# GpSimd start-up constants reordered, and the tile iota built in two parts

A Trainium2 kernel in raw Bass, reviewed for correctness before it was run.

## The reference

~~~python
import numpy as np
import jax
import jax.numpy as jnp
def _softmax(x, axis=-1):
    return jax.nn.softmax(x, axis=axis)
def _gelu(x):
    return jax.nn.gelu(x, approximate=True)
def _silu(x):
    return jax.nn.silu(x)
def _sigmoid(x):
    return jax.nn.sigmoid(x)
def _layernorm(x, axis=-1, eps=1e-05):
    m = jnp.mean(x, axis=axis, keepdims=True)
    v = jnp.var(x, axis=axis, keepdims=True)
    return (x - m) / jnp.sqrt(v + eps)
def _scatter_add(tgt, idx, src, axis=0):
    return tgt.at[idx].add(src)
def _segment_sum(src, seg, n):
    return jax.ops.segment_sum(src, seg, n)
kernel_name = 'mk_gnn_preln_d1_gnn_r32_d2c505'
def setup_inputs(seed: int=0):
    np.random.seed(seed)
    _w = jnp.asarray
    def _rec_inputs():
        import jax
        import jax.numpy as jnp
        _gk = jax.random.key(seed)
        x = -0.0003713 + 1 * jax.random.normal(jax.random.fold_in(_gk, 1), (50000, 128), jnp.float32)
        src = jax.random.randint(jax.random.fold_in(_gk, 2), (25000,), 0, 50000, jnp.int32)
        dst = jnp.minimum((50000 * jax.random.uniform(jax.random.fold_in(_gk, 3), (25000,)) ** 2.0).astype(jnp.int32), 49999)
        _o = jnp.argsort(dst, stable=True)
        src = src[_o]
        dst = dst[_o]
        edge_attr_128 = 5.93493e-05 + 1.00006 * jax.random.normal(jax.random.fold_in(_gk, 11), (25000, 128), jnp.float32)
        return (x, src, dst, edge_attr_128)
    x, src, dst, edge_attr_128 = _rec_inputs()
    def _L0_gnn_setup():
        import jax, jax.numpy as jnp
        import numpy as np
        N_NODES = 3125
        N_EDGES = 18750
        D = 128
        H = 256
        LN_EPS = 1e-05
        key = jax.random.key(seed)
        ks = jax.random.split(key, 8)
        x = jax.random.normal(ks[0], (N_NODES, D), dtype=jnp.float32)
        edge_index = jax.random.randint(ks[1], (2, N_EDGES), 0, N_NODES, dtype=jnp.int64)
        edge_attr = jax.random.normal(ks[2], (N_EDGES, D), dtype=jnp.float32)
        s1 = 1.0 / np.sqrt(H)
        s2 = 1.0 / np.sqrt(H)
        W1 = jax.random.uniform(ks[3], (H, H), jnp.float32, -s1, s1)
        b1 = jax.random.uniform(ks[4], (H,), jnp.float32, -s1, s1)
        W2 = jax.random.uniform(ks[5], (H, D), jnp.float32, -s2, s2)
        b2 = jax.random.uniform(ks[6], (D,), jnp.float32, -s2, s2)
        ln_gamma = jnp.ones((D,), jnp.float32)
        ln_beta = jnp.zeros((D,), jnp.float32)
        return {'x': x, 'edge_index': edge_index, 'edge_attr': edge_attr, 'W1': W1, 'b1': b1, 'W2': W2, 'b2': b2, 'ln_gamma': ln_gamma, 'ln_beta': ln_beta}
    _L0_gnn_all = _L0_gnn_setup()
    _L0_gnn_in = {k: v for k, v in _L0_gnn_all.items() if k in ('W1', 'b1', 'W2', 'b2', 'ln_gamma', 'ln_beta')}
    del _L0_gnn_all
    return {'x': x, 'src': src, 'dst': dst, 'edge_attr_128': edge_attr_128, 'L0_gnn_W1': _L0_gnn_in['W1'], 'L0_gnn_b1': _L0_gnn_in['b1'], 'L0_gnn_W2': _L0_gnn_in['W2'], 'L0_gnn_b2': _L0_gnn_in['b2'], 'L0_gnn_ln_gamma': _L0_gnn_in['ln_gamma'], 'L0_gnn_ln_beta': _L0_gnn_in['ln_beta']}
def reference(x, src, dst, edge_attr_128, L0_gnn_W1, L0_gnn_b1, L0_gnn_W2, L0_gnn_b2, L0_gnn_ln_gamma, L0_gnn_ln_beta):
    import jax
    import jax.numpy as jnp
    def _L0_gnn_ref(x, edge_index, edge_attr, W1, b1, W2, b2, ln_gamma, ln_beta):
        import jax, jax.numpy as jnp
        import numpy as np
        N_NODES = 3125
        N_EDGES = 18750
        D = 128
        H = 256
        LN_EPS = 1e-05
        i = edge_index[0]
        agg = jax.ops.segment_sum(edge_attr, i, num_segments=x.shape[0])
        h = jnp.concatenate([x, agg], axis=-1)
        h = jax.nn.silu(h @ W1 + b1)
        h = h @ W2 + b2
        mu = jnp.mean(h, axis=-1, keepdims=True)
        var = jnp.mean(jnp.square(h - mu), axis=-1, keepdims=True)
        h = (h - mu) * jax.lax.rsqrt(var + LN_EPS) * ln_gamma + ln_beta
        return h + x
    edge_index = jnp.stack([src, dst])
    h = jnp.maximum(_layernorm(x, axis=-1), 0.0)
    x = x + _L0_gnn_ref(h, edge_index, edge_attr_128, L0_gnn_W1, L0_gnn_b1, L0_gnn_W2, L0_gnn_b2, L0_gnn_ln_gamma, L0_gnn_ln_beta)
    return x
_drawn_inputs = setup_inputs
def setup_inputs(seed=0):
    import zlib
    import numpy as np
    out = dict(_drawn_inputs(seed))
    spreads = {'L0_gnn_ln_gamma': (1.0, 0.2), 'L0_gnn_ln_beta': (0.0, 0.1)}
    factors = {}
    for name, (base, spread) in spreads.items():
        noise = np.random.default_rng([zlib.crc32(name.encode()), seed]).standard_normal(out[name].shape)
        drawn = base * np.exp(spread * noise) if base else spread * noise
        out[name] = jnp.asarray(drawn.astype(out[name].dtype))
    for name, factor in factors.items():
        out[name] = (out[name] * factor).astype(out[name].dtype)
    return out
~~~

## The kernel before

This version passed the check below.

Parts that the change does not touch are left out, as marked.

~~~python
import math
from contextlib import ExitStack
import concourse.bass as bass
from concourse import mybir
F32 = mybir.dt.float32
F32R = mybir.dt.float32r
F16 = mybir.dt.float16
BF16 = mybir.dt.bfloat16
I32 = mybir.dt.int32
U32 = mybir.dt.uint32
ALU = mybir.AluOpType
ACT = mybir.ActivationFunctionType
P = 128
TILES = 8
HALF = TILES // 2
BLOCK = P * TILES
RING = 3
X_RING = 6
X_AHEAD = 5
POWERS_LAG = 4
EPS = 1e-5
STREAMS = 4
PAIRS = 2
CAP = P // PAIRS
BIG = 128.0
SORTED = 8
UNROLL = 40
LAG_SLOT = 3
LAG_TABLE = 4 * STREAMS
WINDOW_SPREAD = 4.0
WINDOW_MARGIN = 10.0
RAMP = 3
RSQRT_SEED = 0x5F3759DF
CUBIC = 0.375 ** 0.5
OUTSIDE = (1 << 16) - 1
COLUMN_BITS = 8
class Item:
# ... lines 38 to 45 left out
    def group(self, size, factor=1, more=0):
        return factor * (self.n // size) + more
    def exists(self, count):
        return 0 <= self.n < count
    def is_number(self, n):
        return self.n == n
class Block(Item):
# ... lines 53 to 67 left out
def gnn_layer(nc, x, src, edge_attr, W1, b1, W2, b2, gamma, beta, out):
    nodes, D = x.shape
    edges = edge_attr.shape[0]
    H = W1.shape[1]
    assert D == P and H == 2 * P and nodes % TILES == 0
    NB = -(-nodes // BLOCK)
    LAST_ROWS = (nodes - (NB - 1) * BLOCK) // TILES
    LAST_PARTS = [rows for rows in (slice(0, LAST_ROWS // 16 * 16), slice(LAST_ROWS // 16 * 16, LAST_ROWS))
                  if rows.start < rows.stop]
    NT = NB * TILES
    EC = next(n for n in range(-(-edges // P), edges + 1) if edges % n == 0 and n % SORTED == 0)
    FULL = edges // EC
    FIRST_BLOCKS = 3
    SMALLS = 11
    STATISTICS_AT = {1: (0,), 2: (1,), 3: (2,), 4: (3,), 5: (4,), 6: (5,), 8: (6,), 9: (7,)}
    LAST_SMALLS = 9
    assert FULL % 16 and 16 < FULL < P and EC < 1 << COLUMN_BITS and nodes <= OUTSIDE < 1 << 16
    assert EC % UNROLL == 0 and UNROLL % STREAMS == 0 and NT <= 512 and SORTED % STREAMS == 0
    def window(n):
        middle = (n + 0.5) / EC
        reach = WINDOW_SPREAD * math.sqrt(middle * (1.0 - middle) / EC) + WINDOW_MARGIN / EC
        first = max(0.0, 1.0 - middle - reach) * nodes
        final = min(1.0, 1.0 - middle + reach) * (nodes - 1)
        return slice(int(first) // BLOCK * TILES, (int(final) // BLOCK + 1) * TILES)
    GROUPS = EC // STREAMS
    def common(g):
        near = [window(n) for n in range(g * STREAMS, (g + 1) * STREAMS)]
        return slice(min(w.start for w in near), max(w.stop for w in near))
    WINDOWS = [common(g) for g in range(GROUPS)]
    WIDEST = max(w.stop - w.start for w in WINDOWS)
    SORTS = [slice(0, SORTED)] + [slice(n, n + 2 * SORTED) for n in range(SORTED, EC, 2 * SORTED)]
    assert SORTS[-1].stop == EC
    GROUP = max(n for n in range(1, 129) if edges % n == 0)
    with ExitStack() as ctx:
        def sb(name, shape, dt):
            return ctx.enter_context(nc.sbuf_tensor(name, shape, dt))
        def psum(name, shape, dt=F32):
            return ctx.enter_context(nc.psum_tensor(name, shape, dt))
        def sem(name):
            return ctx.enter_context(nc.semaphore(name))
        spill = nc.dram_tensor("spill", (NB * BLOCK, D), F32, kind="Internal").ap()
        ident = sb("ident", [P, P], F32)
        ident16 = sb("ident16", [P, P], F16)
        swap16 = sb("swap16", [P, P], F16)
        before = sb("before", [P, P], F16)
        others = sb("others", [P, P], F16)
        zeros16 = sb("zeros16", [P, P], F16)
        iota_tile = sb("iota_tile", [P, NT, STREAMS], F16)
        iota_slot = sb("iota_slot", [P, CAP, STREAMS], F16)
        own_row = sb("own_row", [P, 1], F32)
        iota_node = sb("iota_node", [P, P], F32)
        own_node = sb("own_node", [P, NT], F32)
        own_slot = sb("own_slot", [P, 1], F32)
        neg_big = sb("neg_big", [P, 1], F32)
        cap = sb("cap", [P, 1], F32)
        warm = sb("warm", [P, 1], F32)
        srci = sb("srci", [P, EC], I32)
        column_no = sb("column_no", [P, EC], I32)
        keys = sb("keys", [P, EC], F32)
        top = sb("top", [P, EC], F32)
# ... lines 128 to 140 left out
        junk_rank = sb("junk_rank", [P, STREAMS, WIDEST], BF16)
        junk_excess = sb("junk_excess", [P, PAIRS, NT], BF16)
        counts_last = sb("counts_last", [P, PAIRS, NT], F16)
        total = sb("total", [P, PAIRS, NT], F16)
        excess = sb("excess", [P, PAIRS], F32)
        words = sb("words", [P, PAIRS, NT], F16)
        word_i = [sb(f"word_i{w}", [P, NT], I32) for w in range(2)]
        edge_column = sb("edge_column", [P, NT], I32)
        edge_row = sb("edge_row", [P, NT], I32)
        part_low = sb("part_low", [P, NT], I32)
        part_high = sb("part_high", [P, NT], I32)
        edge_f = sb("edge_f", [P, NT], F32)
        empty = sb("empty", [P, NT], F32)
        own_part = sb("own_part", [P, NT], F32)
        slot_edge = sb("slot_edge", [P, NT], U32)
        slot_node = sb("slot_node", [P, NT], F32)
        first_part = sb("first_part", [P, HALF], F32)
        first_edge = sb("first_edge", [P, HALF], U32)
# ... lines 159 to 175 left out
        X = [sb(f"X{j}", [P, TILES, D], F32) for j in range(X_RING)]
        H0 = [sb(f"H0{j}", [P, TILES, D], F32) for j in range(RING)]
        R = [sb(f"R{j}", [P, TILES, D], F32) for j in range(RING)]
        G = [sb(f"G{j}", [P, TILES, D], F32) for j in range(RING)]
        HOT = [sb(f"HOT{j}", [P, TILES, P], F32) for j in range(RING)]
        hi = [sb(f"hi{c}", [P, 2, HALF * P], F32R) for c in range(2)]
        lo = [sb(f"lo{c}", [P, 2, HALF * P], F32R) for c in range(2)]
        S = [sb(f"S{c}", [P, 2, HALF * P], F32) for c in range(2)]
        T = [sb(f"T{c}", [P, HALF, D], F32) for c in range(2)]
        stats = [sb(f"stat{i}", [P, TILES, 6], F32) for i in range(2)]
        msum = sb("msum", [P, TILES], F32)
        mdif = sb("mdif", [P, TILES], F32)
        m2 = sb("m2", [P, TILES], F32)
        mdd = sb("mdd", [P, TILES], F32)
        var = sb("var", [P, 2 * TILES], F32)
        guess = [sb(f"guess{i}", [P, 2 * TILES], F32) for i in range(2)]
        guess_sq = sb("guess_sq", [P, 2 * TILES], F32)
        guess_off = sb("guess_off", [P, 2 * TILES], F32)
        rstd = [sb(f"rstd{j}", [P, 2 * TILES], F32) for j in range(POWERS_LAG)]
        shift = [sb(f"shift{j}", [P, TILES], F32) for j in range(RING)]
        meansq = [sb(f"meansq{j}", [P, TILES], F32) for j in range(RING)]
        junk_sq = sb("junk_sq", [P, 2, TILES, D], BF16)
        za = psum("za", [P, 2, HALF * P])
        pre = [psum(f"pre{m}", [P, 512]) for m in range(2)]
        y = [psum(f"y{i}", [P, 512]) for i in range(4)]
        table, slot_word = y[0:2], y[2:4]
        counts = [pre[0][:], pre[1][:], za[:, 0, :], za[:, 1, :]]
        src_loaded, weights_loaded = sem("src_loaded"), sem("weights_loaded")
        src_filled, slots_iota, late_const = sem("src_filled"), sem("slots_iota"), sem("late_const")
        pool_const, dve_const = sem("pool_const"), sem("dve_const")
        before_made, zeros_made = sem("before_made"), sem("zeros_made")
        dve_step, sort_step = sem("dve_step"), sem("sort_step")
        unpacked, fields_made, words_ready = sem("unpacked"), sem("fields_made"), sem("words_ready")
        w1h_ready, w1l_ready, means_ready, w2c_ready = sem("w1h_ready"), sem("w1l_ready"), sem("means_ready"), sem("w2c_ready")
        gather_zeroed = sem("gather_zeroed")
        ranks_copied = sem("ranks_copied")
        tile_hot, slot_step, slot_hot = sem("tile_hot"), sem("slot_step"), sem("slot_hot")
        counted, ranked, slot_free = sem("counted"), sem("ranked"), sem("slot_free")
        totals_done, excess_known = sem("totals_done"), sem("excess_known")
        counts_done, counts_copied = sem("counts_done"), sem("counts_copied")
        words_copied, words_placed = [sem(f"words_copied{i}") for i in range(PAIRS)], sem("words_placed")
        spill_known, slots_ready = sem("spill_known"), sem("slots_ready")
        pool_step = sem("pool_step")
        spill_zeroed, spill_added = sem("spill_zeroed"), sem("spill_added")
        x_loaded = [sem(f"x_loaded{j}") for j in range(X_RING)]
        stored = [sem(f"stored{j}") for j in range(RING)]
        gathered = [[sem(f"gathered{j}{c}") for c in range(2)] for j in range(RING)]
        bn_done, small, powers_done = sem("bn_done"), sem("small"), sem("powers_done")
        h0_done, turn_done, hot_done, agg_done = sem("h0_done"), sem("turn_done"), sem("hot_done"), sem("agg_done")
        hi_done, lo_done = sem("hi_done"), sem("lo_done")
        pre_done, silu_done, y_done = sem("pre_done"), sem("silu_done"), sem("y_done")
        squares_done, biased = sem("squares_done"), sem("biased")
        xb_done, r_done, t_done, out_done = sem("xb_done"), sem("r_done"), sem("t_done"), sem("out_done")
        first_ready, words_read, tried = sem("first_ready"), sem("words_read"), sem("tried")
# ... lines 230 to 239 left out
        def tiles_near(column):
            return WINDOWS[column.group(STREAMS)]
        def width(column):
            return slice(0, tiles_near(column).stop - tiles_near(column).start)
        def place(column):
            return column.ring(UNROLL) // STREAMS
        last = Block(NB - 1)
        def rows_of(b):
            return LAST_ROWS if b.is_number(NB - 1) else P
        last_y = [y[2 * last.ring(2) + 1][:, 0:D], za[:, 0, 0:D], za[:, 1, 0:D], pre[0][:, 0:D]]
        block = ctx.enter_context(nc.Block())
        @block.sync
        def _(sp):
# ... lines 253 to 257 left out
            sp.dma_start(b1c[:], b1.rearrange("(k p) -> p k", p=P),
                         allow_slow_non_contiguous=True).then_inc(weights_loaded, 16)
            sp.dma_start(gammas[:], gamma.partition_broadcast(P)).then_inc(weights_loaded, 16)
            sp.dma_start(betas[:], beta.partition_broadcast(P)).then_inc(weights_loaded, 16)
            sp.dma_start(b2f[:], b2.partition_broadcast(P)).then_inc(weights_loaded, 16)
            def load(b):
                at_least(sp, h0_done, b.half(0, 1, 2 - 2 * X_RING))
                at_least(sp, xb_done, b.number(1, 1 - X_RING))
                rows = LAST_ROWS if b.is_number(NB - 1) else P
                sp.dma_start(X[b.xj][0:rows], x[bass.ds(b.number(BLOCK), rows * TILES), :]
                             .rearrange("(p t) d -> p t d", t=TILES)).then_inc(x_loaded[b.xj], 16)
            def store(b):
                at_least(sp, out_done, b.half(0, 1, 2))
                rows = LAST_ROWS if b.is_number(NB - 1) else P
                sp.dma_start(out[bass.ds(b.number(BLOCK), rows * TILES), :]
                             .rearrange("(p t) d -> p t d", t=TILES), R[b.j][0:rows]).then_inc(stored[b.j], 16)
            for n in range(X_AHEAD):
                load(Block(n))
            def step(b):
                if b.plus(X_AHEAD).exists(NB):
                    load(b.plus(X_AHEAD))
                if not b.is_number(0) and not b.is_number(1):
                    store(b.plus(-2))
            run_blocks(step)
            store(Block(NB - 2))
            to = out[(NB - 1) * BLOCK:nodes, :].rearrange("(p t) d -> p t d", t=TILES)
            for c in range(2):
                s = slice(c * HALF, (c + 1) * HALF)
                sp.wait_ge(last_out, (c + 1) * HALF)
                for rows in LAST_PARTS:
                    sp.dma_start(to[rows, s, :], R[last.j][rows, s, :]).then_inc(stored[last.j], 16)
            for j in range(RING):
                sp.wait_ge(stored[j], 16 * (len(range(j, NB, RING)) + (j == last.j) * (2 * len(LAST_PARTS) - 1)))
        @block.gpsimd
        def _(pool):
            nc.gpsimd.memset(srci[:], OUTSIDE).then_inc(src_filled, 1)
            nc.gpsimd.memset(ident[:], 0.0).then_inc(pool_step, 1)
            nc.gpsimd.memset(before[:], 1.0).then_inc(pool_step, 1)
            pool.wait_ge(pool_step, 2)
            nc.gpsimd.affine_select(out=ident[:], in_=ident[:], compare_op=ALU.not_equal, fill=1.0, base=0,
                                    pattern=[[-1, P]], channel_multiplier=1).then_inc(pool_step, 1)
            nc.gpsimd.affine_select(out=before[:], in_=before[:], compare_op=ALU.is_gt, fill=0.0, base=0,
                                    pattern=[[1, P]], channel_multiplier=-1).then_inc(pool_step, 1)
            pool.wait_ge(pool_step, 4)
            nc.gpsimd.affine_select(out=before[:], in_=before[:], compare_op=ALU.not_equal, fill=BIG, base=0,
                                    pattern=[[-1, P]], channel_multiplier=1).then_inc(before_made, 1)
            small_iota = dict(allow_small_or_imprecise_dtypes=True)
            nc.gpsimd.iota(column_no[:], [[1, EC]], base=1, channel_multiplier=0)
            nc.gpsimd.iota(own_row[:], [[1, 1]], base=0, channel_multiplier=1, **small_iota)
            done = nc.gpsimd.iota(iota_tile[:], [[1, NT], [0, STREAMS]], base=0, channel_multiplier=0, **small_iota)
            done.then_inc(pool_const, 1)
            nc.gpsimd.iota(iota_slot[:, :, 0:PAIRS], [[1, CAP], [0, PAIRS]], base=0, channel_multiplier=0, **small_iota)
            nc.gpsimd.iota(iota_slot[:, :, PAIRS:STREAMS], [[-1, CAP], [0, STREAMS - PAIRS]], base=CAP - 1,
                           channel_multiplier=0, **small_iota).then_inc(slots_iota, 1)
            pool.wait_ge(tile_hot, 1)
            nc.gpsimd.tensor_copy(ident16[:], ident[:])
            nc.gpsimd.tensor_copy(swap16[:, 0:CAP], ident[:, CAP:P])
            nc.gpsimd.tensor_copy(swap16[:, CAP:P], ident[:, 0:CAP])
            nc.gpsimd.iota(iota_node[:], [[1, P]], base=0, channel_multiplier=0, **small_iota)
            nc.gpsimd.iota(own_slot[:], [[1, 1]], base=0, channel_multiplier=1, **small_iota)
            done = nc.gpsimd.iota(own_node[:], [[BLOCK, NB], [1, TILES]], base=0, channel_multiplier=TILES, **small_iota)
            done.then_inc(late_const, 1)
            def add_up_spill():
                pool.wait_ge(late_const, 1)
                rows_zeroed = P * TILES
                with pool.Fori(0, NB) as n:
                    pool.dma_start(spill[bass.ds(n * rows_zeroed, rows_zeroed), :]
                                   .rearrange("(p t) d -> p t d", t=TILES), G[RING - 1][:]).then_inc(spill_zeroed, 16)
                pool.wait_ge(spill_zeroed, 16 * NB)
                with pool.Fori(0, edges // GROUP) as g:
                    first = pool.snap(g * GROUP)
                    with pool.Fori(0, GROUP) as i:
                        node = pool.value_load(src[bass.ds(first + i, 1)].rearrange("(a b) -> a b", a=1),
                                               min_val=0, max_val=nodes - 1)
                        pool.dma_start(spill[bass.ds(node, 1), :], edge_attr[bass.ds(first + i, 1), :],
# ... lines 333 to 337 left out
            def pace(b, c, k):
                if c == 0 and k == 0:
                    at_least(pool, lo_done, b.half(1, 1, 1))
                elif c == 0 and k == 1:
                    at_least(pool, t_done, b.plus(-2).half(0, 1, 1))
                elif c == 0 and k == 2:
                    at_least(pool, out_done, b.plus(-2).half(0, 1, 1))
                elif c == 0:
# ... lines 346 to 354 left out
            def gather(b, c, source, limit, pacer=None, signal=None):
                if b.is_number(FIRST_BLOCKS) and c == 0:
                    pool.wait_ge(slots_ready, 2)
                at_least(pool, agg_done, b.half(0, 1, 2 - 2 * RING))
                for t in range(c * HALF, (c + 1) * HALF):
                    if pacer is not None:
                        pace(pacer, c, t - c * HALF)
                    nc.gpsimd.indirect_dma_start(
                        G[b.j][:, t, :], None, source,
                        bass.IndirectOffsetOnAxis(ap=slot_edge[:, bass.ds(b.number(TILES, t), 1)], axis=0),
                        bounds_check=limit, oob_is_err=False).then_inc(signal or gathered[b.j][c], 16)
            def gather_first(limit):
                for t in range(HALF):
                    nc.gpsimd.indirect_dma_start(
                        G[0][:, t, :], None, edge_attr,
                        bass.IndirectOffsetOnAxis(ap=first_edge[:, bass.ds(t, 1)], axis=0),
# ... lines 371 to 381 left out
            edge_limit = pool.to_reg(edges - 1)
            nc.gpsimd.memset(no_edge[:], 0).then_inc(pool_step, 1)
            pool.wait_ge(pool_step, 5)
            nc.gpsimd.indirect_dma_start(
# ... lines 386 to 407 left out
        def _(act):
            act.wait_ge(dve_const, 1)
            nc.scalar.activation(warm[:], neg_big[:], ACT.Silu)
            act.wait_ge(zeros_made, 1)
# ... lines 412 to 421 left out
            act.wait_ge(counts_done, 1)
            nc.scalar.copy(counts_last[:], za[:, :, 0:NT]).then_inc(counts_copied, 1)
            def excess_of(s):
                act.wait_ge(totals_done, s + 1)
# ... lines 426 to 428 left out
            act.wait_ge(slot_free, EC + UNROLL)
            nc.scalar.copy(words[:, 1, :], table[1][:, 0:NT]).then_inc(words_copied[1], 1)
            excess_of(1)
            act.wait_ge(weights_loaded, 16 * 6)
# ... lines 433 to 516 left out
        def _(pe):
# ... lines 518 to 526 left out
            add = dict(start=False, stop=True, skip_group_check=True)
            pe.wait_ge(dve_const, 2)
            def column_step(column):
                early, late = column.plus(-STREAMS), column.plus(-LAG_TABLE)
# ... lines 531 to 550 left out
            for w in range(2):
# ... lines 552 to 555 left out
                done.then_inc(words_placed, 1)
            def keep_busy(count):
                for i in range(count):
                    nc.tensor.matmul(pre[i % 2][:].rearrange("p (t d) -> p t d", d=D), zeros16[:],
# ... lines 560 to 569 left out
            def sum_edges(b, c):
# ... lines 571 to 574 left out
                else:
                    pe.wait_ge(gathered[b.j][c], 16 * HALF * (b.lap(1, 1) - (b.j == 0 and c == 0)))
                pe.wait_ge(hot_done, b.number(1, 1))
                for t in range(HALF):
# ... lines 579 to 583 left out
            def layer1(b, c):
# ... lines 585 to 588 left out
                for m in range(2):
                    at_least(pe, silu_done, b.half(c, 2, m - 1))
                    cols = slice(m * P, (m + 1) * P)
                    for k in range(2):
                        nc.tensor.matmul(pre[m][:, w], w1h[:, k, cols], hi[c][:, k, w], start=(k == 0), stop=False)
# ... lines 594 to 599 left out
            def zero_last():
                for w in range(2):
                    done = nc.tensor.matmul(last_y[1 + w], zeros16[:], zeros16[:], start=True, stop=True)
                done.then_inc(za_zeroed, 1)
            def layer2(b, c):
                places = [y[2 * b.ring(2) + c][:, t * D:(t + 1) * D] for t in range(HALF)]
                if b.is_number(NB - 1) and c:
                    places = last_y
                r = rows_of(b)
                if b.is_number(0) and c == 0:
                    pe.wait_ge(w2c_ready, 1)
                pe.wait_ge(biased, b.half(c, 1, 1))
                pe.wait_ge(silu_done, b.half(c, 2, 2))
                for t in range(HALF):
                    for m in range(2):
                        done = nc.tensor.matmul(places[t][0:r], S[c][:, m, t * r:(t + 1) * r],
                                                w2c[:, m, :], start=False, stop=True, skip_group_check=True)
                    if b.is_number(NB - 1) and c:
                        done.then_inc(y_tile, 1)
                if not b.is_number(NB - 1) or not c:
                    done.then_inc(y_done, 1)
            pe.wait_ge(totals_done, 2)
# ... lines 622 to 626 left out
            def step(b):
                for c in range(2):
# ... lines 629 to 637 left out
                    else:
                        layer1(b, c)
                        if b.is_number(NB - 1) and c:
                            zero_last()
                        if b.half(c) > RAMP and c:
                            layer2(b, 0)
                        elif b.half(c) > RAMP:
                            layer2(b.plus(-1), 1)
            run_blocks(step)
            layer2(Block(NB - 1), 1)
        @block.vector
        def _(dve):
            steps = [0]
            def link(instruction):
                steps[0] += 1
                instruction.then_inc(dve_step, 1)
                dve.wait_ge(dve_step, steps[0])
            nc.vector.memset(cap[:], float(CAP))
            nc.vector.memset(neg_big[:], -BIG).then_inc(dve_const, 1)
            nc.vector.memset(zeros16[:], 0.0).then_inc(zeros_made, 1)
            for j in range(RING):
                nc.vector.memset(meansq[j][:], 1.0)
            dve.wait_ge(before_made, 1)
            nc.vector.tensor_scalar(out=others[:], in0=before[:], scalar1=-1.0, scalar2=1.0,
                                    op0=ALU.mult, op1=ALU.add).then_inc(dve_const, 1)
            shr, shl, band = ALU.logical_shift_right, ALU.logical_shift_left, ALU.bitwise_and
            dve.wait_ge(pool_const, 1)
            dve.wait_ge(src_loaded, 16 * 2)
            nc.vector.scalar_tensor_tensor(out=keys[:], in0=srci[:], scalar=float(1 << COLUMN_BITS), in1=column_no[:],
                                           op0=ALU.mult, op1=ALU.add).then_inc(sort_step, 1)
            def largest(n):
                dve.wait_ge(sort_step, 2 * n + 1)
                nc.vector.max(out=top[:, n * SORTED:(n + 1) * SORTED], in_=keys[:]).then_inc(sort_step, 1)
            def strike(n):
                dve.wait_ge(sort_step, 2 * n + 2)
                nc.vector.match_replace(out=keys[:], in_to_replace=top[:, n * SORTED:(n + 1) * SORTED],
                                        in_values=keys[:], imm_value=-1.0).then_inc(sort_step, 1)
            def field(dst, at, s1, o1, s2, o2):
                return nc.vector.tensor_scalar(out=dst[:, at], in0=top_i[:, at], scalar1=s1, scalar2=s2, op0=o1, op1=o2)
            def as_integers(at, number):
                dve.wait_ge(sort_step, 2 * (at.stop // SORTED))
                nc.vector.tensor_copy(top_i[:, at], top[:, at]).then_inc(unpacked, 1)
            def tile_fields(at, number):
                dve.wait_ge(unpacked, 3 * number + 1)
                field(tile_high, at, 10 + COLUMN_BITS, shr, 3, shl)
                field(tile_low, at, COLUMN_BITS, shr, TILES - 1, band).then_inc(unpacked, 1)
            def tiles(at, number):
                dve.wait_ge(unpacked, 3 * number + 2)
                nc.vector.tensor_tensor(out=tile_of[:, at], in0=tile_high[:, at], in1=tile_low[:, at],
                                        op=ALU.add).then_inc(unpacked, 1)
            def word_fields(at, number):
# ... lines 689 to 691 left out
            def words_of(at, number):
                dve.wait_ge(fields_made, number + 1)
                nc.vector.scalar_tensor_tensor(out=word[:, 0, at], in0=node_low[:, at], scalar=float(1 << COLUMN_BITS),
                                               in1=column_of[:, at], op0=ALU.mult, op1=ALU.add)
                nc.vector.tensor_scalar(out=word[:, 1, at], in0=node_high[:, at], scalar1=float(P), scalar2=own_row[:],
                                        op0=ALU.mult, op1=ALU.add).then_inc(words_ready, 1)
            def statistics(b, t):
# ... lines 699 to 704 left out
            def powers(b):
                count = [0]
                def link_small(instruction):
                    count[0] += 1
                    instruction.then_inc(small, 1)
                    place = count[0] - 1
                    if place == 0 and b.is_number(1):
                        one_hots(b)
                    if place == 0 and b.plus(-1).exists(NB) and b.n > 2:
                        one_hots(b.plus(-1))
                    if b.plus(1).exists(NB) and b.n > 3:
                        for t in STATISTICS_AT.get(place, ()):
                            statistics(b.plus(1), t)
                    if b.plus(-3).exists(NB):
                        if place == 2:
                            residual(b.plus(-3))
                    dve.wait_ge(small, b.number(SMALLS, count[0]))
                stat = stats[b.ring(2)]
                at_least(dve, powers_done, b.number())
# ... lines 724 to 754 left out
            def sort_place(g):
                return g.number() - SORTS[sort_number(g)].start // STREAMS
            def sort_first(g):
                here, ahead = sort_number(g), sort_number(g) + 1
                if sort_place(g) == 0 and ahead < len(SORTS):
                    largest(2 * ahead - 1)
                elif sort_place(g) == 1 and ahead < len(SORTS):
                    largest(2 * ahead)
                elif sort_place(g) == 2 and ahead + 1 < len(SORTS):
                    strike(2 * ahead)
            def sort_second(g):
                here, ahead = sort_number(g), sort_number(g) + 1
                if sort_place(g) == 0:
                    if ahead < len(SORTS):
                        strike(2 * ahead - 1)
                    word_fields(SORTS[here], here)
                elif sort_place(g) == 1:
                    words_of(SORTS[here], here)
                    if ahead < len(SORTS):
                        as_integers(SORTS[ahead], ahead)
                elif sort_place(g) == 2 and ahead < len(SORTS):
                    tile_fields(SORTS[ahead], ahead)
            def sort_third(g):
                ahead = sort_number(g) + 1
                if sort_number(g) == 0 and sort_place(g) == 1:
                    strike(2 * ahead)
                    tile_fields(SORTS[ahead], ahead)
                    tiles(SORTS[ahead], ahead)
                elif sort_place(g) == 2 and ahead < len(SORTS):
                    tiles(SORTS[ahead], ahead)
            def copy_ranks(g):
                dve.wait_ge(ranked, g.number(STREAMS, STREAMS))
                columns = slice(g.number(STREAMS), g.number(STREAMS, STREAMS))
                nc.vector.tensor_copy(rank16[:, columns], rank[:, columns]).then_inc(ranks_copied, 1)
            def is_slot_of(g):
                if g.is_number(0):
                    dve.wait_ge(slots_iota, 1)
                dve.wait_ge(ranks_copied, g.number(1, 1))
                at_least(dve, slot_hot, g.number())
                columns = slice(g.number(STREAMS), g.number(STREAMS, STREAMS))
                nc.vector.tensor_tensor(out=is_slot[:], in0=iota_slot[:],
                                        in1=rank16[:, columns].unsqueeze(1).to_broadcast([P, CAP, STREAMS]),
                                        op=ALU.is_equal).then_inc(slot_step, 1)
            def hot_slot_of(g):
                dve.wait_ge(slot_step, g.number(1, 1))
                dve.wait_ge(words_ready, sort_number(g) + 1)
                columns = slice(g.number(STREAMS), g.number(STREAMS, STREAMS))
                nc.vector.tensor_tensor(out=hot_slot[:, g.ring(UNROLL // STREAMS)],
                                        in0=is_slot[:].unsqueeze(1).to_broadcast([P, 2, CAP, STREAMS]),
                                        in1=word[:, :, columns].unsqueeze(2).to_broadcast([P, 2, CAP, STREAMS]),
                                        op=ALU.mult).then_inc(slot_hot, 1)
            def group_step(g):
                late = g.plus(-LAG_SLOT)
                if late.exists(GROUPS):
                    copy_ranks(late)
                if g.exists(GROUPS):
                    sort_first(g)
                    if sort_place(g) == 0:
                        dve.wait_ge(unpacked, 3 * sort_number(g) + 3)
                    near = WINDOWS[g.number()]
                    w = near.stop - near.start
                    dve.wait_ge(slot_free, g.number(STREAMS, STREAMS))
                    columns = slice(g.number(STREAMS), g.number(STREAMS, STREAMS))
                    nc.vector.tensor_tensor(out=hot_tile[:, g.ring(UNROLL // STREAMS), 0:w], in0=iota_tile[:, near],
                                            in1=tile_of[:, columns].unsqueeze(1).to_broadcast([P, w, STREAMS]),
                                            op=ALU.is_equal).then_inc(tile_hot, 1)
                    sort_second(g)
                if late.exists(GROUPS):
                    is_slot_of(late)
                if g.exists(GROUPS):
                    sort_third(g)
                if late.exists(GROUPS):
                    hot_slot_of(late)
            largest(0)
            strike(0)
            as_integers(SORTS[0], 0)
            tile_fields(SORTS[0], 0)
            tiles(SORTS[0], 0)
            for n in range(GROUPS + LAG_SLOT):
                group_step(Item(n))
            dve.wait_ge(counts_copied, 1)
            def total_of(s):
                nc.vector.tensor_tensor(out=total[:, s, :], in0=counts[s][:, 0:NT], in1=counts_last[:, s, :],
                                        op=ALU.add).then_inc(totals_done, 1)
            total_of(0)
            dve.wait_ge(slot_free, EC + UNROLL)
            nc.vector.tensor_copy(words[:, 0, :], table[0][:, 0:NT]).then_inc(words_copied[0], 1)
            total_of(1)
            def spill_flags():
                dve.wait_ge(excess_known, PAIRS)
                link(nc.vector.tensor_scalar(out=spilled[:], in0=excess[:, 0:1], scalar1=excess[:, 1:2], scalar2=2 * NT * CAP - edges + 0.5,
                                             op0=ALU.add, op1=ALU.is_ge))
                nc.vector.tensor_copy(spilled_i[:], spilled[:]).then_inc(spill_known, 1)
# ... lines 848 to 867 left out
            def slot_tables(at):
# ... lines 869 to 880 left out
                link(nc.vector.tensor_scalar(out=slot_node[:, at], in0=slot_node[:, at], scalar1=kept[:],
                                             scalar2=own_slot[:], op0=ALU.mult, op1=ALU.add))
            first_tables, other_tables = slice(0, FIRST_BLOCKS * TILES), slice(FIRST_BLOCKS * TILES, NT)
            dve.wait_ge(late_const, 1)
            dve.wait_ge(words_placed, 2)
            table_words(first_tables)
            edge_fields(first_tables)
            here = slice(0, HALF)
            link(edge_numbers(here, first_part[:]))
            or_nowhere(first_edge[:], first_part[:], here).then_inc(first_ready, 1)
# ... lines 891 to 970 left out
            def last_powers(c, between):
                count = [0]
                s = slice(c * HALF, (c + 1) * HALF)
                def link_last(instruction):
                    count[0] += 1
                    instruction.then_inc(last_small, 1)
                    between(count[0] - 1)
                    dve.wait_ge(last_small, c * LAST_SMALLS + count[0])
                dve.wait_ge(squares_done, last.half(c, 1, 1))
                link_last(nc.vector.tensor_scalar(out=var[:, s], in0=meansq[last.j][:, s], scalar1=EPS, scalar2=None,
# ... lines 981 to 1031 left out
_INS = ['x', 'src', 'edge_attr_128', 'L0_gnn_W1', 'L0_gnn_b1', 'L0_gnn_W2', 'L0_gnn_b2', 'L0_gnn_ln_gamma',
        'L0_gnn_ln_beta']
def kernel(**inputs):
# ... lines 1035 to 1040 left out
    for name in _INS:
        a = _np.ascontiguousarray(inputs[name])
        arrays[f"in_{name}_dram"] = a
        args.append(nc.dram_tensor(f"in_{name}_dram", a.shape, _mybir.dt.from_np(a.dtype), kind="ExternalInput").ap())
    shape = _np.asarray(inputs['x']).shape
    args.append(nc.dram_tensor("out_dram", shape, _mybir.dt.float32, kind="ExternalOutput").ap())
# ... lines 1047 to 1050 left out
~~~

## The change

The VectorE sort needs `column_no` from GpSimd, and `words_of` needs `own_row`, yet the sort used to wait on a semaphore that also covered the much longer `iota_tile`. The change builds the two small iotas first and signals them with `columns_counted`. It then writes `iota_tile` in two pieces, the window of the first group first, each counted by `tiles_counted`. VectorE waits for a piece only before the group that first reads it, so the sort and the first one-hot can start earlier.

~~~diff
--- before.py
+++ after.py
@@ -95,9 +95,9 @@
         return slice(min(w.start for w in near), max(w.stop for w in near))
     WINDOWS = [common(g) for g in range(GROUPS)]
     WIDEST = max(w.stop - w.start for w in WINDOWS)
     SORTS = [slice(0, SORTED)] + [slice(n, n + 2 * SORTED) for n in range(SORTED, EC, 2 * SORTED)]
-    assert SORTS[-1].stop == EC
+    assert SORTS[-1].stop == EC and WINDOWS[0].stop == NT
     GROUP = max(n for n in range(1, 129) if edges % n == 0)
     with ExitStack() as ctx:
         def sb(name, shape, dt):
             return ctx.enter_context(nc.sbuf_tensor(name, shape, dt))
@@ -201,9 +201,9 @@
         table, slot_word = y[0:2], y[2:4]
         counts = [pre[0][:], pre[1][:], za[:, 0, :], za[:, 1, :]]
         src_loaded, weights_loaded = sem("src_loaded"), sem("weights_loaded")
         src_filled, slots_iota, late_const = sem("src_filled"), sem("slots_iota"), sem("late_const")
-        pool_const, dve_const = sem("pool_const"), sem("dve_const")
+        columns_counted, tiles_counted, dve_const = sem("columns_counted"), sem("tiles_counted"), sem("dve_const")
         before_made, zeros_made = sem("before_made"), sem("zeros_made")
         dve_step, sort_step = sem("dve_step"), sem("sort_step")
         unpacked, fields_made, words_ready = sem("unpacked"), sem("fields_made"), sem("words_ready")
         w1h_ready, w1l_ready, means_ready, w2c_ready = sem("w1h_ready"), sem("w1l_ready"), sem("means_ready"), sem("w2c_ready")
@@ -290,8 +290,11 @@
                 sp.wait_ge(stored[j], 16 * (len(range(j, NB, RING)) + (j == last.j) * (2 * len(LAST_PARTS) - 1)))
         @block.gpsimd
         def _(pool):
             nc.gpsimd.memset(srci[:], OUTSIDE).then_inc(src_filled, 1)
+            small_iota = dict(allow_small_or_imprecise_dtypes=True)
+            nc.gpsimd.iota(column_no[:], [[1, EC]], base=1, channel_multiplier=0)
+            nc.gpsimd.iota(own_row[:], [[1, 1]], base=0, channel_multiplier=1, **small_iota).then_inc(columns_counted, 1)
             nc.gpsimd.memset(ident[:], 0.0).then_inc(pool_step, 1)
             nc.gpsimd.memset(before[:], 1.0).then_inc(pool_step, 1)
             pool.wait_ge(pool_step, 2)
             nc.gpsimd.affine_select(out=ident[:], in_=ident[:], compare_op=ALU.not_equal, fill=1.0, base=0,
@@ -300,13 +303,12 @@
                                     pattern=[[1, P]], channel_multiplier=-1).then_inc(pool_step, 1)
             pool.wait_ge(pool_step, 4)
             nc.gpsimd.affine_select(out=before[:], in_=before[:], compare_op=ALU.not_equal, fill=BIG, base=0,
                                     pattern=[[-1, P]], channel_multiplier=1).then_inc(before_made, 1)
-            small_iota = dict(allow_small_or_imprecise_dtypes=True)
-            nc.gpsimd.iota(column_no[:], [[1, EC]], base=1, channel_multiplier=0)
-            nc.gpsimd.iota(own_row[:], [[1, 1]], base=0, channel_multiplier=1, **small_iota)
-            done = nc.gpsimd.iota(iota_tile[:], [[1, NT], [0, STREAMS]], base=0, channel_multiplier=0, **small_iota)
-            done.then_inc(pool_const, 1)
+            for tiles_here in (WINDOWS[0], slice(0, WINDOWS[0].start)):
+                count = tiles_here.stop - tiles_here.start
+                nc.gpsimd.iota(iota_tile[:, tiles_here], [[1, count], [0, STREAMS]], base=tiles_here.start,
+                               channel_multiplier=0, **small_iota).then_inc(tiles_counted, 1)
             nc.gpsimd.iota(iota_slot[:, :, 0:PAIRS], [[1, CAP], [0, PAIRS]], base=0, channel_multiplier=0, **small_iota)
             nc.gpsimd.iota(iota_slot[:, :, PAIRS:STREAMS], [[-1, CAP], [0, STREAMS - PAIRS]], base=CAP - 1,
                            channel_multiplier=0, **small_iota).then_inc(slots_iota, 1)
             pool.wait_ge(tile_hot, 1)
@@ -660,9 +662,9 @@
             dve.wait_ge(before_made, 1)
             nc.vector.tensor_scalar(out=others[:], in0=before[:], scalar1=-1.0, scalar2=1.0,
                                     op0=ALU.mult, op1=ALU.add).then_inc(dve_const, 1)
             shr, shl, band = ALU.logical_shift_right, ALU.logical_shift_left, ALU.bitwise_and
-            dve.wait_ge(pool_const, 1)
+            dve.wait_ge(columns_counted, 1)
             dve.wait_ge(src_loaded, 16 * 2)
             nc.vector.scalar_tensor_tensor(out=keys[:], in0=srci[:], scalar=float(1 << COLUMN_BITS), in1=column_no[:],
                                            op0=ALU.mult, op1=ALU.add).then_inc(sort_step, 1)
             def largest(n):
@@ -812,8 +814,12 @@
                     if sort_place(g) == 0:
                         dve.wait_ge(unpacked, 3 * sort_number(g) + 3)
                     near = WINDOWS[g.number()]
                     w = near.stop - near.start
+                    if g.is_number(0):
+                        dve.wait_ge(tiles_counted, 1)
+                    if g.is_number(1):
+                        dve.wait_ge(tiles_counted, 2)
                     dve.wait_ge(slot_free, g.number(STREAMS, STREAMS))
                     columns = slice(g.number(STREAMS), g.number(STREAMS, STREAMS))
                     nc.vector.tensor_tensor(out=hot_tile[:, g.ring(UNROLL // STREAMS), 0:w], in0=iota_tile[:, near],
                                             in1=tile_of[:, columns].unsqueeze(1).to_broadcast([P, w, STREAMS]),
~~~

## The check

The check is the build for the chip, then a run in the instruction-level simulator with its race detector on. The run must end, and the outputs must be finite and agree with the reference within bounds. The ways it can end:

A. it passes
B. a data race: two accesses to the same memory (SBUF, PSUM or DRAM) that nothing orders, a PSUM bank conflict among them
C. a semaphore race: a wait that different increments can meet, or an increment or clear that is not ordered with a wait and can change what the wait sees
D. deadlock or hang: instructions wait on each other for ever, whether the build finds the cycle, the simulator stops, or the run times out
E. NaN or inf turns up in an output or on the way
F. wrong values: finite, but they differ from the reference by more than the check allows
G. a read of memory that was never written or still holds another tile's data, or an access out of bounds
H. the build refuses the kernel: no space, an operand or instruction that the hardware rules do not allow, or a check of the builder such as low-precision accumulation
I. the chip stops the program with an error

## The review, before the run

**Sizes.** With 50000 nodes and 25000 edges, `NB` = 49, `NT` = 392, `EC` = 200, `FULL` = 125 and `GROUPS` = 50.

- For column 0 the upper bound clips to 1.0, so the stop is (49999 // 1024 + 1) * 8 = 392. The new `assert ... WINDOWS[0].stop == NT` therefore holds.
- For column 3 the reach is about 0.087 and `first` is about 44770, so the start is 43 * 8 = 344. `WINDOWS[0]` is 344:392.
- The two pieces are 344:392 and 0:344. Together they cover all 392 tiles without overlap, and neither is empty.

**`iota_tile` contents.** Each piece uses `[[1, count], [0, STREAMS]]` with `base=tiles_here.start`. Element t therefore still holds t, repeated over four streams, as before. The largest value, 391, is exact in F16. The output slice `[P, count, STREAMS]` matches the pattern.

**`iota_tile` ordering (the place that deserves the least trust).**
- Group 0 reads only 344:392, after `dve.wait_ge(tiles_counted, 1)`. The first increment belongs to exactly that piece.
- Pool may still be writing 0:344 at that time. Per partition that is bytes 0 to 2751, against reads from byte 2752 on, so nothing is shared.
- Group 1 covers columns 4 to 7. For column 7 `first` is about 42938, so its window starts at 328 and it needs the second piece. `dve.wait_ge(tiles_counted, 2)` stands before its read.
- Later groups follow on the same VectorE stream, so both pieces are already ordered before them.
- The order of the tuple matters, and it is right: `WINDOWS[0]` comes first in the loop.

**`column_no` and `own_row`.**
- `columns_counted` is attached to the `own_row` iota, while `column_no` just before it carries no increment. The earlier version used the same form: both were covered by a later iota's `pool_const`, and that passed.
- `keys` reads `column_no` after the wait. `words_of` reads `own_row` later on the same engine.
- The Trainium skill's "GPSIMD Engine Reference" warns that consecutive Pool instructions do not order the Q7 cores against each other. None of the moved iotas reads anything, and each writes bytes that no other Pool instruction touches, so no Pool-to-Pool dependency arises.

**Orderings formerly implied by `pool_const`.**
- `ident` and `before` were finished ahead of it. VectorE still has `dve.wait_ge(before_made, 1)`, which follows both in Pool order.
- `srci` is still protected by `src_filled` and `src_loaded`.

**Counts.**
- `columns_counted` gets one increment, and its wait is for 1.
- `tiles_counted` gets two from one engine in order, and its waits are for 1 and then 2. No other producer can meet them.
- `pool_step` still reaches 2, 4 and 5 at its waits, because the moved iotas do not touch it.
- `slots_iota` and `late_const` are unchanged.

**Deadlock.** Pool blocks at `pool.wait_ge(tile_hot, 1)`. VectorE's first `tile_hot` needs `columns_counted`, `before_made` and `tiles_counted` at 1, and Pool issues all of these earlier. The second piece and `slots_iota` are also issued before that wait. Pool's own waits up to that point are only on `pool_step`. No cycle exists.

**Build.**
- `small_iota` is now defined before its first use. `done` is assigned again before its later use.
- `is_number` exists on `Item`, and `group_step` runs in a Python loop, so both waits are emitted once.
- One more semaphore is taken. The visible list is around 75, below the 256 on the core, of which some are reserved.
- `iota_tile` keeps its allocation.
- A remaining reference to `pool_const` in omitted lines would be a build error. Every visible use has been replaced.

**Numerics.** No value that reaches arithmetic changes. Only the time at which the constants are made moves.

Chances: A 95%, B 2%, C 0.5%, D 0.5%, E 0.2%, F 0.5%, G 0.5%, H 0.6%, I 0.2%.

Forecast: A

## The result

The version passed the check. It also gave the right result on a Trainium2 chip.

## Why

**Two writes to `iota_tile`, and reads while the second may be running.** Pool issues the pieces in the order of `for tiles_here in (WINDOWS[0], slice(0, WINDOWS[0].start))`, each with `.then_inc(tiles_counted, 1)`. With 392 tiles, `WINDOWS[0]` is 344:392, so the first increment means that 344:392 is written.

- Group 0 reads exactly that slice after `dve.wait_ge(tiles_counted, 1)`.
- The second piece ends at byte 344 * 4 * 2 = 2752 of each partition, where group 0's read starts. The two may overlap in time because they share no bytes.
- Group 1 starts at tile 328 and reaches into the second piece, so `dve.wait_ge(tiles_counted, 2)` is needed and stands before its `tensor_tensor`.
- Later groups sit behind that wait in VectorE's own queue.

Swapping the tuple would have made the first increment stand for 0:344, and group 0 would then read tiles that nothing had ordered. Leaving out the second wait would have exposed tiles 328 to 343 in group 1. Both are not run.

**Coverage.** The two pieces make up the whole tile only if the first window runs to the end. The changed assert, `WINDOWS[0].stop == NT`, states that. Column 0's stop is (49999 // 1024 + 1) * 8 = 392, so it holds. With a lower stop and no assert, the tiles above it would never be written.

**Values.** `base=tiles_here.start` keeps tile t holding t. Without it both pieces would count from 0, and the one-hot comparison with `tile_of` would miss the tiles in 344:392 (not run). F16 holds 391 exactly.

**One signal for two iotas.** `columns_counted` is attached to the `own_row` iota, and `column_no` before it has no increment. The Trainium skill's "GPSIMD Engine Reference" says each core goes on to the next instruction once it has finished its share, and that an instruction completes when all eight cores have. The increment therefore comes after every core's share of `column_no`. The earlier version relied on the same form through `pool_const`, and it passed. Here `before_made` covers `column_no` as well: it now comes later in Pool's order, and VectorE waits for it before it waits for `columns_counted`. Without that wait, an increment placed ahead of `column_no` would leave the read in `keys` unordered (not run).

**What `pool_const` also covered.** It was attached to the `iota_tile` iota, and came after `ident`, `before`, `column_no` and `own_row`. VectorE's early use of `before` has its own `dve.wait_ge(before_made, 1)`. The reads of `keys`, `words_of` and `hot_tile` are covered by the two new semaphores, and `is_slot_of` by `slots_iota`.

**No cycle.** In Pool's code order, `columns_counted`, `before_made`, both `tiles_counted` increments and `slots_iota` all precede `pool.wait_ge(tile_hot, 1)`. Pool's earlier waits, for `pool_step` at 2 and 4, are met by Pool itself. Had the second piece been moved below `pool.wait_ge(tile_hot, 1)`, group 0 could still have raised `tile_hot`, so that move alone would not close a cycle. Moving both pieces there would: Pool would wait for group 0, and group 0 for Pool. Moving the first piece alone would not, but the second piece's increment would then meet group 0's wait before 344:392 is written (none of these moves was run).

**What is not settled.** No timing is given, so the evidence does not show whether the start became faster. Uses of `iota_tile`, `column_no` or `own_row` in the omitted lines cannot be read here; the pass with the race detector on is the evidence that none is left unordered.

## On a chip

A simulator pass leaves open how far the Q7 cores drift apart on silicon; the Trainium skill's "GPSIMD Engine Reference" warns that consecutive Pool instructions are not a barrier between them. By the code, the moved iotas read no SBUF and VectorE reads their results only after a semaphore. The reported result says the version was right on a Trainium2 chip, but how many runs that covers is not shown.

## The review in hindsight

The forecast was right. The deciding step was working the windows out in numbers: `WINDOWS[0]` as 344:392, then group 1 starting at 328. That showed that the first piece is enough for group 0, that the second wait is needed from group 1, and that the overlapping write and read meet at byte 2752 without sharing any.

One step was thinner than it should be. For `column_no` the review said only that "The earlier version used the same form". That is good evidence but not a reason. The reason is that each core takes Pool instructions in order and completion joins all eight cores, so the later iota's increment covers the earlier one.

The deadlock paragraph listed what the first `tile_hot` needs from Pool, but did not mention `src_loaded` and `slot_free`, on which group 0 also depends. The change leaves both as they were, so the conclusion stands.

## What to carry to other kernels

When one semaphore that covered several constants is split, list every reader that relied on the old wait and find the new wait that now covers it. When a tile is filled in pieces under a counting semaphore, work out with real indices which piece each count stands for, which reader first crosses the boundary, and whether the pieces cover the tile. A split that depends on a property of the sizes should carry an assert, as `WINDOWS[0].stop == NT` does here. On GpSimd, the increment on a later iota covered an earlier iota here; it would not cover a DMA issued from the same engine, and a later Pool instruction that reads what other cores wrote needs a wait or an explicit drain in between.
